# A change to a kernel

A Trainium2 kernel in raw Bass. Each change is traced through the code before it is run; then its result is given, and at the end why.

## The inputs

From the reference program:

~~~python
kernel_name = 'mk_recurrent_d1_jaxref_r4_57a778'
~~~

The reference program's inputs, by name, type and shape:

~~~text
L0_attn_x: float32 [16, 512, 256]
L0_attn_ln0_w: float32 [256]
L0_attn_ln0_b: float32 [256]
L0_attn_ln1_w: float32 [256]
L0_attn_ln1_b: float32 [256]
L0_attn_ln2_w: float32 [256]
L0_attn_ln2_b: float32 [256]
L0_attn_time_decay: float32 [256]
L0_attn_time_first: float32 [256]
L0_attn_tmk: float32 [256]
L0_attn_tmv: float32 [256]
L0_attn_tmr: float32 [256]
L0_attn_Wk: float32 [256, 256]
L0_attn_Wv: float32 [256, 256]
L0_attn_Wr: float32 [256, 256]
L0_attn_Wo: float32 [256, 256]
L0_attn_cmk: float32 [256]
L0_attn_cmr: float32 [256]
L0_attn_Wfk: float32 [1024, 256]
L0_attn_Wfr: float32 [256, 256]
L0_attn_Wfv: float32 [256, 1024]
L0_ffn_Wg: float32 [256, 8]
L0_ffn_W1: float32 [8, 256, 512]
L0_ffn_W2: float32 [8, 512, 256]
~~~

## The kernel

This version passes the check below. Parts that the changes do not touch are left out, as marked.

~~~python
from contextlib import ExitStack
import concourse.bass as bass
from concourse import mybir
F32 = mybir.dt.float32
I32 = mybir.dt.int32
ALU = mybir.AluOpType
ACT = mybir.ActivationFunctionType
# ... lines 8 to 17 stand in the diff
        self.eng, self.sem, self.per_run, self.run, self.waited = eng, sem, per_run, run, waited
        self.k = 0
    def then(self, ins):
        ins.then_inc(self.sem, 1)
        self.k += 1
        return self.k
    def wait(self, k=None):
        self.eng.wait_ge(self.sem, self.run * self.per_run + (self.k if k is None else k))
        if not isinstance(self.run, int):
            self.eng.sem_inc(self.waited)
    def end(self):
        assert self.k == self.per_run, (self.k, self.per_run)
def rwkv_times_moe(nc, x, xT, vec, ln0_w, ln0_b, WkT, WvT, WrT, WoT, WfkT, WfrT, WfvT, Wg, W1, W2,
                   consts, tile_iota, token_ids, pad_rows, sorted_list, xs_rows, out):
    T, C = x.shape
    SEQ = 512
    NB = T // SEQ
    CH = C // P
    J = SEQ // P
    NTILE = T // P
    HID = WfkT.shape[1]
    HC = HID // P
    E, _, F = W1.shape
    FK = F // P
    CAP = max(1, T // E)
# ... lines 43 to 51 stand in the diff
        def sem(name):
            return ctx.enter_context(nc.semaphore(name))
        s_ring = sb("s_ring", [P, 4 * J * C])
        vecs = sb("vecs", [P, CH, len(PARAMS)])
        V = {n: i for i, n in enumerate(PARAMS)}
        wneg = sb("wneg", [P, CH])
        uneg = sb("uneg", [P, CH])
        w0_bc = sb("w0_bc", [P, C])
        b0_bc = sb("b0_bc", [P, C])
        cst = sb("cst", [P, 5, P])
        ident, esum, eprefix, prefix, ones = (cst[:, i, :] for i in range(5))
        stats0 = sb("stats0", [P, NTILE, 2])
        info = sb("info", [P, NTILE, 4])
        place = sb("place", [P, NTILE], I32)
        expert_at = sb("expert_at", [1, NT], I32)
        stats_cur = sb("stats_cur", [P, J, 2])
# ... lines 68 to 73 stand in the diff
        cf2 = sb("cf2", [P, 2, J])
        lnw1 = sb("lnw1", [P, 2, J])
        lnw2 = sb("lnw2", [P, 2, J])
        minus_half = sb("minus_half", [P, NTILE])
        ARENA = 33800
        arena = sb("arena", [P, ARENA])
        at = [0]
        def part(n):
            at[0] += n
            assert at[0] <= ARENA
            return arena[:, at[0] - n:at[0]]
        first_dead = at[0]
        mixA = part(3 * CH * SEQ).rearrange("p (m c t) -> p m c t", m=3, c=CH)
        dmix = part(CH * SEQ).rearrange("p (c t) -> p c t", c=CH)
# ... lines 88 to 93 left out
        pp = part(SEQ + 1)
        aa = part(SEQ + 1)
        bb = part(SEQ + 1)
        att = part(CH * SEQ).rearrange("p (c t) -> p c t", c=CH)
        hT = part(CH * (SEQ + 1)).rearrange("p (c t) -> p c t", c=CH)
        moe_end = at[0]
        hn = part(J * C).rearrange("p (j c) -> p j c", j=J)
        x_in = part(J * C).rearrange("p (j c) -> p j c", j=J)
# ... lines 102 to 104 left out
        wk, wv, wr, wo, wfr = (part(CH * C).rearrange("p (k n) -> p k n", k=CH) for _ in range(5))
        wfk = part(CH * HID).rearrange("p (k n) -> p k n", k=CH)
        wfv = part(HC * C).rearrange("p (k n) -> p k n", k=HC)
        DESK = 10240
        desk = sb("desk", [P, DESK])
        xa = [desk[:, i * 1024:(i + 1) * 1024].rearrange("p (j c) -> p j c", j=J) for i in range(2)]
        xta = [desk[:, 2048 + i * 1024:3072 + i * 1024].rearrange("p (k t) -> p k t", k=CH) for i in range(2)]
        ra = 4096
        NE = NTILE * E
# ... lines 114 to 118 left out
        logits, probs, work, pexp, selT, oneT, win, mask8 = (routing() for _ in range(8))
        small = routing(8 * NTILE)
        mvA = routing(2 * NTILE)
        wg_sb = routing(CH * E)
        wgc = routing(CH * E)
        erev = routing(E)
        gate = routing(NTILE)
        reset = routing(NE)
        ids_sb = routing(NTILE).bitcast(I32)
        tiny = routing(64)
# ... lines 129 to 133 left out
        def ring(n, depth):
            rc[0] += n * depth
            assert rc[0] <= moe_end
            return [arena[:, rc[0] - n * (d + 1):rc[0] - n * d] for d in range(depth)]
        rows = ring(2 * C, RING)
        xn_t = ring(C, 2)
        xnT = [a.rearrange("p (k t) -> p k t", k=CH) for a in ring(C, 2)]
        w1_t = [a.rearrange("p (k f) -> p k f", k=CH) for a in ring(CH * F, 2)]
        hT_t = [a.rearrange("p (f t) -> p f t", f=FK) for a in ring(F, 2)]
        th_t = ring(C, 2)
        out_t = ring(C, RING)
        list_sb = sb("list_sb", [P, NT, 4], I32)
        row_idx = [sb(f"row_idx{i}", [P, 1], I32) for i in range(RING)]
        info_t = [sb(f"info_t{i}", [P, 4], I32) for i in range(RING)]
        psT = ctx.enter_context(nc.psum_tensor("psT", [P, 2, 512], F32))
# ... lines 149 to 156 stand in the diff
        h1_ready mix1_step mix1_done proj_done kvr_ready wkv_step pre_done exp_done att_done o_done
        x2_done ln2_step ln2_stats cf2_ready hn2_ready tr2_done h2_ready mix2_step mix2_done
        kf_done relu_done sq_done fr_done sigf_done kv_done s_done s_step rstd1_step rstd2_step
# ... lines 160 to 162 left out
        S = {n: sem(n) for n in names}
        def tile_row(b):
            return s_ring[:, ds((b & 3) * (J * C), J * C)]
        def wait_run(eng, s, value):
            eng.wait_ge(s, value)
            if not isinstance(value, int):
                eng.sem_inc(S["waited"])
        xT_k = xT.rearrange("(k p) t -> p k t", p=P)
        xrows = x.rearrange("(n p) c -> p n c", p=P)
        xs_store = xs_rows.rearrange("(n p) c -> p n c", p=P)
        y_ps = [psM[:, 2, 0:C], psR[:, 0:C]]
        def steps(eng, step):
            for t in range(-3, RING):
                step(t, t % RING, t // RING)
            with eng.Fori(1, NT // RING - 1) as g:
                for i in range(RING):
                    step(RING * g + i, i, g)
            for t in range(NT - RING, NT):
                step(t, t % RING, t // RING)
# ... lines 182 to 210 stand in the diff
                wait_run(sp, S["x0_ready"], b)
                wait_run(sp, S["x_out"], b * 16)
            def store_s(b):
# ... lines 214 to 223 stand in the diff
                wait_run(sp, S["s_out"], (b - 3) * 16)
                load_x(b)
                store_s(b - 3)
            sp.wait_ge(S["routed"], 1)
            for e in range(E):
                sp.dma_start(w2_sb.rearrange("p (e k f) -> p e k f", e=E, k=FK)[:, e],
                             W2[e].rearrange("(k p) f -> p k f", p=P)).then_inc(S["w2_in"], 16)
            store_s(NB - 3)
            sp.wait_ge(S["mix2_done"], 2 * NB)
            for e in range(E):
                sp.dma_start(w1_sb.rearrange("p (e k f) -> p e k f", e=E, k=CH)[:, e],
                             W1[e].rearrange("(k p) f -> p k f", p=P)).then_inc(S["w1_in"], 16)
            store_s(NB - 2)
            sp.wait_ge(S["list_scattered"], 16 * NTILE)
            sp.dma_start(list_sb[:].rearrange("p n w -> p (n w)"),
                         sorted_list.rearrange("(p n) w -> p (n w)", p=P)).then_inc(S["list_in"], 16)
            store_s(NB - 1)
        @block.gpsimd
# ... lines 242 to 276 stand in the diff
                st = Steps(pool, S[step], 2, b, S["waited"])
                wait_run(pool, S[stats], b + 1)
                pool.tensor_scalar(lnw[:, 0], mv[:, :, 1], EPS, 1.0, ALU.add, ALU.mult)
                st.then(pool.tensor_scalar(lnw[:, 1], mv[:, :, 0], -1.0, 0.0, ALU.mult, ALU.add))
                st.wait()
                st.then(pool.tensor_tensor(cf[:, 0], lnw[:, 0], minus_half[:, 0:J], ALU.pow))
                st.wait()
                pool.tensor_tensor(cf[:, 1], lnw[:, 1], cf[:, 0], ALU.mult).then_inc(S[ready], 1)
                st.end()
            def rstd1(b):
                rstd(b, "ln1_stats", mv1, lnw1, cf1, "rstd1_step", "cf1_ready")
            def rstd2(b):
                rstd(b, "ln2_stats", mv2, lnw2, cf2, "rstd2_step", "cf2_ready")
            def round_(b, listing=False, ahead=True):
                if ahead:
                    rstd1(b + 1)
# ... lines 293 to 300 stand in the diff
                round_(b, True)
            round_(NB - 1, True, False)
            add_to_list(NB)
# ... lines 304 to 313 left out
            pool.wait_ge(S["mix2_done"], 2 * NB)
# ... lines 315 to 318 left out
            pool.wait_ge(S["x_out"], 16 * NB)
            pool.wait_ge(S["s_out"], 16 * NB)
            for t in range(RING):
                gather(t, t)
            with pool.Fori(0, NT // RING - 1) as g:
# ... lines 324 to 328 left out
            for i in range(RING):
                pool.wait_ge(S[f"rows_out{i}"], 16 * (NT // RING))
        @block.scalar
# ... lines 332 to 339 stand in the diff
                if not (isinstance(b, int) and b < 2):
                    wait_run(act, S["tr2_done"], b - 1)
                for j in range(J):
                    ins = act.activation(hn[:, j], x_in[:, j], ACT.Identity,
                                         scale=stats_cur[:, j, 0:1], bias=stats_cur[:, j, 1:2])
                ins.then_inc(S["x0_ready"], 1)
            def norm(b, cf, cf_ready, ready):
                wait_run(act, S[cf_ready], b + 1)
                xs = tile_row(b)
                for j in range(J):
                    ins = act.activation(hn[:, j], xs[:, j * C:(j + 1) * C], ACT.Identity,
                                         scale=cf[:, 0, j:j + 1], bias=cf[:, 1, j:j + 1])
                ins.then_inc(S[ready], 1)
            def affine(b, tr_done, w, bias, ready):
                wait_run(act, S[tr_done], b + 1)
                for c in range(CH):
                    act.activation(hT[:, c, 1:SEQ + 1], psT[:, c, :], ACT.Identity,
                                   scale=vecs[:, c, V[w]:V[w] + 1], bias=vecs[:, c, V[bias]:V[bias] + 1]
                                   ).then_inc(S[ready], 1)
# ... lines 359 to 380 left out
            def exps(b, c):
                act.wait_ge(S["pre_done"], b * CH + (c + 1))
                act.activation(E1[c], E1[c], ACT.Exp).then_inc(S["exp_done"], 1)
                act.activation(E2[c], E2[c], ACT.Exp, scale=-1.0).then_inc(S["exp_done"], 1)
# ... lines 385 to 397 left out
                                   ACT.Tanh, scale=0.5).then_inc(S["sigf_done"], 1)
            def relus(b, lo, hi):
                for h in range(lo, hi):
# ... lines 401 to 407 stand in the diff
                if ffn:
                    relus(b - 1, 2, 4)
                exps(b, 1)
# ... lines 411 to 416 stand in the diff
                    sigmoid_fr(b - 1)
                if ahead:
                    norm1(b + 1)
                    affine1(b + 1)
                norm2(b)
                affine2(b)
                if ahead:
                    take_kvr(b + 1)
            norm0(0)
            norm1(0)
# ... lines 427 to 433 stand in the diff
            square(NB - 1, HC - 1)
            sigmoid_fr(NB - 1)
            def xn(t, i, g):
# ... lines 437 to 441 left out
                act.activation(xn_t[i % 2], rows[i][:, 0:C], ACT.Identity, scale=nf[:, 2:3], bias=nf[:, 3:4]
# ... lines 443 to 460 left out
                if not isinstance(t, int) or t >= 0:
                    tanh(t, i)
# ... lines 463 to 498 stand in the diff
                    ins = pe.matmul(psR[:, 1:2], eprefix, tiny[:, 6:7], start=True, stop=True)
                elif point == 1:
                    for j in range(J):
                        ins = pe.transpose(psR[:, j * P:(j + 1) * P], oneT[:, j * P:(j + 1) * P], ident)
                elif point == 2:
                    ins = pe.matmul(psR[:], prefix, pexp, start=True, stop=True)
                else:
                    ins = pe.matmul(psR[:], ones, pexp, start=True, stop=True)
                ins.then_inc(S["route_pe"], 1)
            nothing = lambda b, point: None
            def turn(b, ready, done):
                wait_run(pe, S[ready], b + 1)
# ... lines 511 to 514 left out
            def turn1(b):
                if not (isinstance(b, int) and b < 2):
                    wait_run(pe, S["h2_ready"], CH * b - CH)
                turn(b, "hn1_ready", "tr1_done")
            def turn2(b):
                wait_run(pe, S["h1_ready"], CH * b + 2 * CH) if not (isinstance(b, int) and b == NB - 1) else None
                turn(b, "hn2_ready", "tr2_done")
            def project(b):
                for m, w in enumerate((wk, wv, wr)):
                    pe.wait_ge(S["mix1_done"], 3 * b + (m + 1))
                    for c in range(CH):
                        u = m * CH + c
                        if u >= 3:
                            pe.wait_ge(S["kvr_ready"], b * (3 * CH) + (u - 2))
                        elif not (isinstance(b, int) and b == 0):
                            if u == 0:
                                wait_run(pe, S["kvr_ready"], b * (3 * CH))
                                if not (isinstance(b, int) and b == 1):
                                    wait_run(pe, S["sigf_done"], 2 * b - 2)
                            else:
                                wait_run(pe, S["x2_done"], b)
                        for k in range(CH):
                            ins = pe.matmul(psM[:, u % 3, :], w[:, k, c * P:(c + 1) * P], mixA[:, m, k, :],
                                            start=(k == 0), stop=(k == CH - 1))
                        ins.then_inc(S["proj_done"], 1)
# ... lines 540 to 549 left out
            def hidden(b, extra, rnd):
                wait_run(pe, S["mix2_done"], 2 * b + 1)
                for h in range(HC):
                    if h < 3:
                        if isinstance(b, int) and b == NB - 1:
                            pe.wait_ge(S["x2_done"], NB)
                            pe.wait_ge(S["sigf_done"], 2 * NB - 2)
# ... lines 557 to 584 left out
            def round_(b, extra, ffn=True, ahead=True):
                if ffn:
                    hidden(b - 1, extra, b)
                    receptance(b - 1)
                    extra(b, 1)
                    channel_out(b - 1, 0)
                    channel_out(b - 1, 1)
                else:
                    extra(b, 0)
                    extra(b, 1)
                project_out(b)
                if ahead:
                    turn1(b + 1)
                extra(b, 2)
                if ffn:
                    channel_out(b - 1, 2)
                    channel_out(b - 1, 3)
                turn2(b)
# ... lines 603 to 616 stand in the diff
            receptance(NB - 1)
            for j in range(J):
                channel_out(NB - 1, j)
            def turn_x(t, i):
# ... lines 621 to 623 left out
                for k in range(CH):
                    ins = pe.transpose(psT[:, i % 2, k * P:(k + 1) * P], xn_t[i % 2][:, k * P:(k + 1) * P], ident)
# ... lines 626 to 635 left out
            def mlp_out(t, i):
# ... lines 637 to 641 left out
                for f in range(FK):
                    ins = pe.matmul(y_ps[i % 2], hT_t[i % 2][:, f, :], w2_sb[:, ds(w + f * C, C)],
# ... lines 644 to 651 left out
                    mlp_out(t, i)
            pe.wait_ge(S["w2_in"], 16 * E)
# ... lines 654 to 736 stand in the diff
                    st.then(v.tensor_tensor(t_f, t_f, kept, ALU.max))
                st.wait()
# ... lines 739 to 752 stand in the diff
                assert R.k == R_COUNTS, R.k
                R.then(v.tensor_tensor_scan(win, ones[:, 0:1].to_broadcast([P, SEQ]), work, 0.0, ALU.mult, ALU.add))
            def select():
                v.wait_ge(S["route_pe"], 1)
                R.then(v.tensor_scalar(tiny[:, 7:8], psR[:, 0:1], -1.0, float(CAP), ALU.mult, ALU.add))
                R.wait()
                R.then(v.tensor_tensor(tiny[:, 8:9], tiny[:, 7:8], psR[:, 1:2], ALU.subtract))
                R.wait()
                R.then(v.scalar_tensor_tensor(win, win, tiny[:, 8:9], work, ALU.is_le, ALU.mult))
                R.wait()
                R.then(v.tensor_tensor(oneT, oneT, win, ALU.add))
                assert R.k == R_SEL, R.k
# ... lines 765 to 795 left out
            def place_tokens():
# ... lines 797 to 832 left out
                R.then(v.scalar_tensor_tensor(place[:], sm(4), float(NT), sm(5), ALU.mult, ALU.add))
                R.then(v.tensor_scalar(info[:, :, 1:2].rearrange("p t o -> p (t o)"), gate, 0.5, None, ALU.mult))
                tw3 = tw[0:1, :].rearrange("p (n e) -> p n e", e=E)
                R.then(v.tensor_tensor(tw3, iota_sb[0:1, :].rearrange("p (n o) -> p n o", o=1).to_broadcast([1, NT, E]),
                                       c8(3)[0:1, :].rearrange("p (o e) -> p o e", o=1).to_broadcast([1, NT, E]), ALU.is_ge))
                R.wait()
                R.then(v.tensor_reduce(win[0:1, 0:NT], tw3, AX_X, ALU.add))
                R.wait()
                R.then(v.tensor_scalar(expert_at[:], win[0:1, 0:NT], float(E - 1), float(CH * F), ALU.min, ALU.mult))
                R.wait()
                v.tensor_copy(tiny[:, 60:61], tiny[:, 0:1]).then_inc(S["routed"], 1)
                R.end()
            nothing = lambda b, point: None
            def list_part(b):
# ... lines 847 to 855 stand in the diff
                    wait_run(v, S["x0_ready"], b)
                v.tensor_copy(stats_cur[:].rearrange("p j s -> p (j s)"),
                              stats0[:].rearrange("p t s -> p (t s)")[:, ds(b * (2 * J), 2 * J)]
                              ).then_inc(S["fetched"], 1)
            def moments(b, mv, st, ready):
                xs = tile_row(b)
                for j in range(J):
                    ins = v.bn_stats(bnst[:, j], xs[:, j * C:(j + 1) * C])
                st.then(ins)
                st.wait()
                for j in range(J):
                    ins = v.bn_aggr(mv[:, j], bnst[:, j])
                ins.then_inc(S[ready], 1)
            def embed(b):
                st = Steps(v, S["embed_step"], 3, b, S["waited"])
# ... lines 871 to 878 left out
            def mix(b, ready, step, outs, done):
                st = Steps(v, S[step], 1, b, S["waited"])
                for c in range(CH):
                    v.wait_ge(S[ready], CH * b + (c + 1))
# ... lines 883 to 936 left out
            def wkv(b, extra):
                st = Steps(v, S["wkv_step"], 14, b, S["waited"])
# ... lines 939 to 946 left out
            def residual1(b):
                st = Steps(v, S["ln2_step"], 1, b, S["waited"])
# ... lines 949 to 954 left out
            def residual2(b):
                st = Steps(v, S["s_step"], 1, b, S["waited"])
# ... lines 957 to 963 left out
                st.end()
            def round_(b, extra, ffn=True, ahead=True, listing=False):
                if ahead:
                    fetch(b + 1)
                wkv(b, extra)
                if ahead:
                    embed(b + 1)
                extra(b, 2)
                residual1(b)
                if ahead:
                    mix1(b + 1)
                extra(b, 3)
                if ffn:
                    residual2(b - 1)
# ... lines 978 to 990 stand in the diff
            round_(NB - 1, nothing, ahead=False, listing=True)
            list_part(NB)
            residual2(NB - 1)
            def take_index(t, i):
                src = list_sb[:, t, 0:1] if isinstance(t, int) else list_sb[:, ds(t, 1), 0:1].rearrange("p n w -> p (n w)")
                v.tensor_copy(row_idx[i][:], src).then_inc(S["idx_ready"], 1)
            def take_info(t, i, g):
                if not (isinstance(t, int) and t < RING):
                    wait_run(v, S[f"rows_out{i}"], g * 16)
                src = list_sb[:, t, :] if isinstance(t, int) else list_sb[:, ds(t, 1), :].rearrange("p n w -> p (n w)")
                v.tensor_copy(info_t[i][:], src).then_inc(S["info_ready"], 1)
            def mlp_input(t, i):
                src = expert_at[0:1, t:t + 1] if isinstance(t, int) else expert_at[0:1, ds(t, 1)]
# ... lines 1004 to 1010 left out
            def combine(t, i, g):
                st = Steps(v, S["combine_step"], 2, t, S["waited"])
# ... lines 1013 to 1019 left out
                v.tensor_tensor(out_t[i], th, rows[i][:, 0:C], ALU.add).then_inc(S["combined"], 1)
# ... lines 1021 to 1037 left out
def kernel(**inputs):
# ... lines 1039 to 1043 left out
    T, C = x.shape
    E = a["L0_ffn_Wg"].shape[1]
    names = dict(ln1_w="ln1_w", ln1_b="ln1_b", ln2_w="ln2_w", ln2_b="ln2_b", decay="time_decay",
                 first="time_first", tmk="tmk", tmv="tmv", tmr="tmr", cmk="cmk", cmr="cmr")
    p = np.arange(P)
    same = p[:, None] % E == p[None, :] % E
    consts = np.concatenate([
# ... lines 1051 to 1077 left out
~~~

## The check

Each version is built for the chip and then run in the instruction-level simulator with its race detector on. The run must end, and the outputs must be finite and agree with the reference within bounds. A version can fail by a data race, a semaphore race, a deadlock, NaN or inf, wrong values, a read of memory that it has not written, or a refusal by the build. The simulator fills memory that was never written with NaN and refuses most reads of bytes that still belong to an earlier tile.

## Change 1, to the kernel above

~~~diff
--- before.py
+++ after.py
@@ -8,10 +8,12 @@
 AX_X = mybir.AxisListType.X
 ds = bass.ds
 P = 128
-BIT_ROUNDS = 8
-LIST_ROUND = BIT_ROUNDS + 1
+ROUTER_ROUNDS = 3
+BIT_ROUND = 4
+SELECT_ROUND = BIT_ROUND + 7
+LIST_ROUND = SELECT_ROUND + 1
 RING = 6
-R_PEXP, R_COUNTS, R_SEL, R_ONEHOT, R_KEPT, R_ALL = 7, 10, 15, 27, 28, 51
+R_PEXP, R_COUNTS, R_SEL, R_ONEHOT, R_KEPT, R_ALL = 9, 13, 18, 30, 31, 54
 PARAMS = ["ln1_w", "ln1_b", "ln2_w", "ln2_b", "decay", "first", "tmk", "tmv", "tmr", "cmk", "cmr"]
 class Steps:
     def __init__(self, eng, sem, per_run, run, waited):
@@ -43,9 +45,9 @@
     EPS = 1e-5
     NT = sorted_list.shape[0] // P
     NCH = NTILE // J
-    LT = NTILE // (NB - LIST_ROUND + 1)
+    LT = -(-NTILE // (NB - LIST_ROUND + 1))
     assert CH == 2 and J == 4 and E * NCH == P and NT >= NTILE + E - 1 and NT % RING == 0
-    assert LT * (NB - LIST_ROUND + 1) == NTILE and 4 * BIT_ROUNDS >= 30
+    assert NB == 4 * (ROUTER_ROUNDS + 1) and BIT_ROUND == ROUTER_ROUNDS + 1
     with ExitStack() as ctx:
         def sb(name, shape, dt=F32):
             return ctx.enter_context(nc.sbuf_tensor(name, shape, dt))
@@ -68,6 +70,8 @@
         place_cur = sb("place_cur", [P, LT], I32)
         info_cur = sb("info_cur", [P, LT, 4], I32)
         bnst = sb("bnst", [P, J, 6])
+        bnst0 = sb("bnst0", [P, J, 6])
+        mv0 = sb("mv0", [P, J, 2])
         mv1 = sb("mv1", [P, J, 2])
         mv2 = sb("mv2", [P, J, 2])
         cf1 = sb("cf1", [P, 2, J])
@@ -149,8 +153,8 @@
         psM = ctx.enter_context(nc.psum_tensor("psM", [P, 3, 512], F32))
         psKV = ctx.enter_context(nc.psum_tensor("psKV", [P, 2, 512], F32))
         psR = ctx.enter_context(nc.psum_tensor("psR", [P, 512], F32))
-        names = """waited params_in consts_in xa_in0 xa_in1 xta_in0 xta_in1 weights_in wg_in halved
-        a_step a_stats logits_done logits_kept wg_mean wg_ready decay_exp pool_const
+        names = """waited params_in ident_in consts_in xa_in0 xa_in1 xta_in0 xta_in1 weights_in proj_w_in wg_in halved
+        a_step a_stats logits_done logits_kept wg_mean wg_ready decay_exp pool_const columns_set
         var_ready pow_ready bit_step bit_counted bit_summed route_step route_pe route_exp_in route_exp_out
         probs_turned routed pads_out list_cur list_scattered list_in w1_in w2_in
         x_in x_out s_out fetched x0_ready embed_step ln1_stats cf1_ready hn1_ready tr1_done
@@ -182,29 +186,40 @@
         block = ctx.enter_context(nc.Block())
         @block.sync
         def _(sp):
+            def load_tokens(n):
+                if n >= 2:
+                    sp.wait_ge(S["a_stats"], n - 1)
+                sp.dma_start(xa[n % 2], xrows[:, n * J:(n + 1) * J, :]).then_inc(S[f"xa_in{n % 2}"], 16)
+            def load_channels(n):
+                if n >= 2:
+                    sp.wait_ge(S["logits_done"], n - 1)
+                sp.dma_start(xta[n % 2], xT_k[:, :, n * SEQ:(n + 1) * SEQ]).then_inc(S[f"xta_in{n % 2}"], 16)
+            def load_weights(ready, *pairs):
+                for w_sb, w_dram in pairs:
+                    sp.dma_start(w_sb, w_dram.rearrange("(k p) n -> p k n", p=P)).then_inc(S[ready], 16)
+            load_tokens(0)
+            load_tokens(1)
+            sp.dma_start(x_in, xrows[:, 0:J, :]).then_inc(S["x_in"], 16)
             sp.dma_start(vecs[:], vec.rearrange("(c p) n -> p c n", p=P)).then_inc(S["params_in"], 16)
+            sp.dma_start(w0_bc[:], ln0_w.partition_broadcast(P)).then_inc(S["params_in"], 16)
+            sp.dma_start(b0_bc[:], ln0_b.partition_broadcast(P)).then_inc(S["params_in"], 16)
+            load_tokens(2)
+            load_tokens(3)
+            sp.dma_start(cst[:], consts[:, 0:5 * P].rearrange("p (i q) -> p i q", i=5)).then_inc(S["ident_in"], 16)
+            load_weights("proj_w_in", (wk, WkT), (wv, WvT), (wr, WrT))
             sp.dma_start(wg_sb.rearrange("p (k e) -> p k e", k=CH),
                          Wg.rearrange("(k p) e -> p k e", p=P)).then_inc(S["wg_in"], 16)
-            sp.dma_start(cst[:], consts[:, 0:5 * P].rearrange("p (i q) -> p i q", i=5)).then_inc(S["consts_in"], 16)
+            load_channels(0)
+            load_channels(1)
+            load_weights("weights_in", (wo, WoT), (wfv, WfvT), (wfk, WfkT), (wfr, WfrT))
             sp.dma_start(erev, consts[:, 5 * P:5 * P + E]).then_inc(S["consts_in"], 16)
             sp.dma_start(iota_sb[0:1, :], tile_iota).then_inc(S["consts_in"], 16)
             sp.dma_start(ids_sb, token_ids).then_inc(S["consts_in"], 16)
-            sp.dma_start(w0_bc[:], ln0_w.partition_broadcast(P)).then_inc(S["params_in"], 16)
-            sp.dma_start(b0_bc[:], ln0_b.partition_broadcast(P)).then_inc(S["params_in"], 16)
-            for i in range(2):
-                sp.dma_start(xa[i], xrows[:, i * J:(i + 1) * J, :]).then_inc(S[f"xa_in{i}"], 16)
-                sp.dma_start(xta[i], xT_k[:, :, i * SEQ:(i + 1) * SEQ]).then_inc(S[f"xta_in{i}"], 16)
-            with sp.Fori(1, NB // 2) as g:
-                for i in range(2):
-                    sp.wait_ge(S["a_stats"], 2 * g + (i - 1))
-                    sp.dma_start(xa[i], xrows[:, ds(g * (2 * J) + i * J, J), :]).then_inc(S[f"xa_in{i}"], 16)
-                    sp.wait_ge(S["logits_done"], 2 * g + (i - 1))
-                    sp.dma_start(xta[i], xT_k[:, :, ds(g * (2 * SEQ) + i * SEQ, SEQ)]).then_inc(S[f"xta_in{i}"], 16)
-            for w_sb, w_dram in ((wk, WkT), (wv, WvT), (wr, WrT), (wo, WoT), (wfr, WfrT), (wfk, WfkT), (wfv, WfvT)):
-                sp.dma_start(w_sb, w_dram.rearrange("(k p) n -> p k n", p=P)).then_inc(S["weights_in"], 16)
             sp.dma_start(sorted_list, pad_rows).then_inc(S["pads_out"], 16)
             def load_x(b):
                 sp.dma_start(x_in, xrows[:, ds(b * J, J), :]).then_inc(S["x_in"], 16)
+                store_x(b)
+            def store_x(b):
                 wait_run(sp, S["x_in"], b * 16 + 16)
                 sp.dma_start(xs_store[:, ds(b * J, J), 0:C], x_in).then_inc(S["x_out"], 16)
             def x_free(b):
@@ -214,10 +229,17 @@
                 wait_run(sp, S["s_done"], b + 1)
                 sp.dma_start(xs_store[:, ds(b * J, J), C:2 * C],
                              tile_row(b).rearrange("p (j c) -> p j c", j=J)).then_inc(S["s_out"], 16)
-            load_x(0)
-            for b in (1, 2, 3):
-                x_free(b)
-                load_x(b)
+            store_x(0)
+            for b in range(ROUTER_ROUNDS):
+                x_free(b + 1)
+                load_x(b + 1)
+                for n in range(4 * b + 2, 4 * b + 6):
+                    if b or n >= 4:
+                        load_tokens(n)
+                    load_channels(n)
+            for n in (NB - 2, NB - 1):
+                load_tokens(n)
+                load_channels(n)
             store_s(0)
             with sp.Fori(4, NB) as b:
                 x_free(b)
@@ -242,35 +264,38 @@
         def _(pool):
             pool.memset(minus_half[:], -0.5).then_inc(S["pool_const"], 1)
             pool.wait_ge(S["pool_const"], 1)
-            st = Steps(pool, S["pow_ready"], 8, 0, S["waited"])
             mv = mvA.rearrange("p (n s) -> p n s", s=2)
-            mean, var = mv[:, :, 0], mv[:, :, 1]
             sv = small.rearrange("p (k n) -> p k n", n=NTILE)
-            pool.wait_ge(S["var_ready"], 1)
-            st.then(pool.tensor_scalar(sv[:, 0], var, EPS, 1.0, ALU.add, ALU.mult))
-            st.wait()
-            st.then(pool.tensor_tensor(info[:, :, 2], sv[:, 0], minus_half[:], ALU.pow))
-            st.wait()
-            pool.tensor_tensor(sv[:, 1], var, info[:, :, 2], ALU.mult)
-            st.then(pool.tensor_scalar(sv[:, 2], mean, -1.0, 0.0, ALU.mult, ALU.add))
-            st.wait()
-            st.then(pool.tensor_tensor(sv[:, 3], sv[:, 1], info[:, :, 2], ALU.mult))
-            st.wait()
-            st.then(pool.tensor_scalar(sv[:, 4], sv[:, 3], EPS, 1.0, ALU.add, ALU.mult))
-            st.wait()
-            st.then(pool.tensor_tensor(sv[:, 5], sv[:, 4], minus_half[:], ALU.pow))
-            st.wait()
-            st.then(pool.tensor_tensor(stats0[:, :, 0], sv[:, 5], info[:, :, 2], ALU.mult))
-            st.wait()
-            pool.tensor_tensor(stats0[:, :, 1], sv[:, 2], stats0[:, :, 0], ALU.mult)
-            st.then(pool.tensor_tensor(info[:, :, 3], sv[:, 2], info[:, :, 2], ALU.mult))
-            st.end()
+            def norm_scales(g):
+                st = Steps(pool, S["pow_ready"], 8, g, S["waited"])
+                n = slice(g * 4 * J, (g + 1) * 4 * J)
+                mean, var, half = mv[:, n, 0], mv[:, n, 1], minus_half[:, n]
+                scale0, offset0, r, offset = stats0[:, n, 0], stats0[:, n, 1], info[:, n, 2], info[:, n, 3]
+                pool.wait_ge(S["a_step"], 8 * g + 8)
+                st.then(pool.tensor_scalar(sv[:, 0, n], var, EPS, 1.0, ALU.add, ALU.mult))
+                st.wait()
+                st.then(pool.tensor_tensor(r, sv[:, 0, n], half, ALU.pow))
+                st.wait()
+                pool.tensor_tensor(sv[:, 1, n], var, r, ALU.mult)
+                st.then(pool.tensor_scalar(sv[:, 2, n], mean, -1.0, 0.0, ALU.mult, ALU.add))
+                st.wait()
+                st.then(pool.tensor_tensor(sv[:, 3, n], sv[:, 1, n], r, ALU.mult))
+                st.wait()
+                st.then(pool.tensor_scalar(sv[:, 4, n], sv[:, 3, n], EPS, 1.0, ALU.add, ALU.mult))
+                st.wait()
+                st.then(pool.tensor_tensor(sv[:, 5, n], sv[:, 4, n], half, ALU.pow))
+                st.wait()
+                st.then(pool.tensor_tensor(scale0, sv[:, 5, n], r, ALU.mult))
+                st.wait()
+                pool.tensor_tensor(offset0, sv[:, 2, n], scale0, ALU.mult)
+                st.then(pool.tensor_tensor(offset, sv[:, 2, n], r, ALU.mult))
+                st.end()
             def add_to_list(b):
                 n = b - LIST_ROUND + 1
                 wait_run(pool, S["list_cur"], n)
                 if isinstance(b, int) and b == LIST_ROUND:
                     pool.wait_ge(S["pads_out"], 16)
-                for j in range(LT):
+                for j in range(NTILE - (n - 1) * LT if b is NB else LT):
                     pool.indirect_dma_start(sorted_list[:, :], bass.IndirectOffsetOnAxis(place_cur[:, j:j + 1], axis=0),
                                             info_cur[:, j, :], None).then_inc(S["list_scattered"], 16)
             def rstd(b, stats, mv, lnw, cf, step, ready):
@@ -293,8 +318,12 @@
                 rstd2(b)
                 if listing:
                     add_to_list(b)
+            norm_scales(0)
             rstd1(0)
-            with pool.Fori(0, LIST_ROUND) as b:
+            for b in range(ROUTER_ROUNDS):
+                round_(b)
+                norm_scales(b + 1)
+            with pool.Fori(ROUTER_ROUNDS, LIST_ROUND) as b:
                 round_(b)
             round_(LIST_ROUND, True)
             with pool.Fori(LIST_ROUND + 1, NB - 1) as b:
@@ -332,8 +361,6 @@
         def _(act):
             act.wait_ge(S["params_in"], 48)
             act.activation(wneg[:], vecs[:, :, V["decay"]], ACT.Exp).then_inc(S["decay_exp"], 1)
-            act.wait_ge(S["route_exp_in"], 1)
-            act.activation(probs, logits, ACT.Exp).then_inc(S["route_exp_out"], 1)
             def norm0(b):
                 wait_run(act, S["fetched"], b + 1)
                 wait_run(act, S["x_in"], 16 * b + 16)
@@ -401,7 +428,7 @@
                     relu(b, h)
                     if h:
                         square(b, h - 1)
-            def round_(b, ffn, ahead):
+            def round_(b, ffn, ahead, softmax=False):
                 if ffn:
                     relus(b - 1, 0, 2)
                 exps(b, 0)
@@ -411,6 +438,9 @@
                 if ffn:
                     relus(b - 1, 4, HC)
                     square(b - 1, HC - 1)
+                if softmax:
+                    act.wait_ge(S["route_exp_in"], 1)
+                    act.activation(probs, logits, ACT.Exp).then_inc(S["route_exp_out"], 1)
                 if ahead:
                     norm0(b + 1)
                 if ffn:
@@ -427,7 +457,10 @@
             affine1(0)
             take_kvr(0)
             round_(0, False, True)
-            with act.Fori(1, NB - 1) as b:
+            with act.Fori(1, ROUTER_ROUNDS) as b:
+                round_(b, True, True)
+            round_(ROUTER_ROUNDS, True, True, softmax=True)
+            with act.Fori(BIT_ROUND, NB - 1) as b:
                 round_(b, True, True)
             round_(NB - 1, True, False)
             relus(NB - 1, 0, HC)
@@ -463,36 +496,35 @@
             steps(act, step)
         @block.tensor
         def _(pe):
-            pe.wait_ge(S["consts_in"], 64)
-            pe.wait_ge(S["wg_in"], 16)
-            for k in range(CH):
-                ins = pe.matmul(psR[:, 0:E], ones, wg_sb[:, k * E:(k + 1) * E], start=(k == 0), stop=(k == CH - 1))
-            ins.then_inc(S["wg_mean"], 1)
-            pe.wait_ge(S["wg_ready"], 1)
-            def router(g, first):
-                for i in range(2):
-                    pe.wait_ge(S[f"xta_in{i}"], g * 16 + 16)
-                    if not first:
-                        wait_run(pe, S["logits_kept"], 2 * g + (i - 1))
+            def router_weights():
+                pe.wait_ge(S["wg_in"], 16)
+                for k in range(CH):
+                    ins = pe.matmul(psR[:, 0:E], ones, wg_sb[:, k * E:(k + 1) * E], start=(k == 0), stop=(k == CH - 1))
+                ins.then_inc(S["wg_mean"], 1)
+                pe.wait_ge(S["wg_ready"], 1)
+            def router(n, q, g):
+                pe.wait_ge(S[f"xta_in{q % 2}"], g * 16 + 16)
+                if not (isinstance(n, int) and n < 4):
+                    wait_run(pe, S["logits_kept"], n - 3)
+                for j in range(J):
+                    for k in range(CH):
+                        ins = pe.matmul(psR[:, (q * J + j) * E:(q * J + j + 1) * E], xta[q % 2][:, k, j * P:(j + 1) * P],
+                                        wgc[:, k * E:(k + 1) * E], start=(k == 0), stop=(k == CH - 1))
+                ins.then_inc(S["logits_done"], 1)
+            def router_point(b, point):
+                router(b * 4 + (4 + point), point, b * 2 + (2 + point // 2))
+            def sum_bit(b, point):
+                pe.wait_ge(S["bit_counted"], (b - BIT_ROUND) * 4 + (point + 3))
+                pe.matmul(psR[:, 0:1], esum, tiny[:, 4:5], start=True, stop=True).then_inc(S["bit_summed"], 1)
+            def softmax(b, point):
+                if point == 1:
+                    pe.wait_ge(S["route_step"], R_PEXP)
                     for j in range(J):
-                        for k in range(CH):
-                            ins = pe.matmul(psKV[:, i, j * E:(j + 1) * E], xta[i][:, k, j * P:(j + 1) * P],
-                                            wgc[:, k * E:(k + 1) * E], start=(k == 0), stop=(k == CH - 1))
-                    ins.then_inc(S["logits_done"], 1)
-            router(0, True)
-            with pe.Fori(1, NB // 2) as g:
-                router(g, False)
-            pe.wait_ge(S["route_step"], R_PEXP)
-            for j in range(J):
-                ins = pe.transpose(psT[:, 0, j * P:(j + 1) * P], pexp[:, j * P:(j + 1) * P], ident)
-            ins.then_inc(S["probs_turned"], 1)
-            def sum_bit(b, point):
-                k = b * 4 + point
-                pe.wait_ge(S["bit_counted"], k + 1)
-                pe.matmul(psR[:, 0:1], esum, tiny[:, 4:5], start=True, stop=True).then_inc(S["bit_summed"], 1)
+                        ins = pe.transpose(psR[:, j * P:(j + 1) * P], pexp[:, j * P:(j + 1) * P], ident)
+                    ins.then_inc(S["probs_turned"], 1)
+                elif point >= 2:
+                    sum_bit(b, point)
             def route(b, point):
-                if b != BIT_ROUNDS:
-                    return
                 pe.wait_ge(S["route_step"], (R_COUNTS, R_SEL, R_ONEHOT, R_KEPT)[point])
                 if point == 0:
                     pe.matmul(psR[:, 0:1], esum, tiny[:, 5:6], start=True, stop=True)
@@ -603,14 +635,22 @@
                 if ahead:
                     project(b + 1)
                 extra(b, 3)
+            pe.wait_ge(S["ident_in"], 16)
+            turn1(0)
+            pe.wait_ge(S["proj_w_in"], 48)
+            project(0)
+            router_weights()
+            for n in range(4):
+                router(n, n, n // 2)
             pe.wait_ge(S["halved"], 1)
-            turn1(0)
-            project(0)
-            round_(0, sum_bit, ffn=False)
-            with pe.Fori(1, BIT_ROUNDS) as b:
+            round_(0, router_point, ffn=False)
+            with pe.Fori(1, ROUTER_ROUNDS) as b:
+                round_(b, router_point)
+            round_(ROUTER_ROUNDS, softmax)
+            with pe.Fori(BIT_ROUND, SELECT_ROUND) as b:
                 round_(b, sum_bit)
-            round_(BIT_ROUNDS, route)
-            with pe.Fori(BIT_ROUNDS + 1, NB - 1) as b:
+            round_(SELECT_ROUND, route)
+            with pe.Fori(LIST_ROUND, NB - 1) as b:
                 round_(b, nothing)
             round_(NB - 1, nothing, ahead=False)
             hidden(NB - 1, nothing, NB)
@@ -654,83 +694,92 @@
             steps(pe, step)
         @block.vector
         def _(v):
-            v.wait_ge(S["decay_exp"], 1)
-            v.tensor_scalar(wneg[:], wneg[:], -1.0, None, ALU.mult)
-            v.tensor_scalar(uneg[:], vecs[:, :, V["first"]], -1.0, None, ALU.mult)
-            v.wait_ge(S["wg_mean"], 1)
-            for k in range(CH):
-                ins = v.scalar_tensor_tensor(wgc[:, k * E:(k + 1) * E], psR[:, 0:E], -1.0 / C,
-                                             wg_sb[:, k * E:(k + 1) * E], ALU.mult, ALU.add)
-            ins.then_inc(S["wg_ready"], 1)
+            v.memset(hT[:, :, 0:1], 0.0)
+            v.memset(pp[:, 0:1], -1e38)
+            v.memset(aa[:, 0:1], 0.0)
+            v.memset(bb[:, 0:1], 0.0).then_inc(S["columns_set"], 1)
+            v.wait_ge(S["columns_set"], 1)
+            def prepare():
+                v.wait_ge(S["decay_exp"], 1)
+                v.tensor_scalar(wneg[:], wneg[:], -1.0, None, ALU.mult)
+                v.tensor_scalar(uneg[:], vecs[:, :, V["first"]], -1.0, None, ALU.mult)
+                v.wait_ge(S["weights_in"], 16 * 4)
+                v.tensor_scalar(wo.rearrange("p k n -> p (k n)"), wo.rearrange("p k n -> p (k n)"), 0.5, None, ALU.mult)
+                v.tensor_scalar(wfv.rearrange("p k n -> p (k n)"), wfv.rearrange("p k n -> p (k n)"), 0.5, None,
+                                ALU.mult).then_inc(S["halved"], 1)
+                v.wait_ge(S["halved"], 1)
+            def router_weights():
+                v.wait_ge(S["wg_mean"], 1)
+                for k in range(CH):
+                    ins = v.scalar_tensor_tensor(wgc[:, k * E:(k + 1) * E], psR[:, 0:E], -1.0 / C,
+                                                 wg_sb[:, k * E:(k + 1) * E], ALU.mult, ALU.add)
+                ins.then_inc(S["wg_ready"], 1)
             def statistics(b, i, g):
                 st = Steps(v, S["a_step"], 2, b, S["waited"])
-                v.wait_ge(S[f"xa_in{i}"], g * 16 + 16)
+                wait_run(v, S[f"xa_in{i}"], g * 16 + 16)
                 for j in range(J):
-                    ins = v.bn_stats(bnst[:, j], xa[i][:, j])
+                    ins = v.bn_stats(bnst0[:, j], xa[i][:, j])
                 ins.then_inc(S["a_stats"], 1)
                 wait_run(v, S["a_stats"], b + 1)
                 for j in range(J):
-                    ins = v.bn_aggr(mv1[:, j], bnst[:, j])
+                    ins = v.bn_aggr(mv0[:, j], bnst0[:, j])
                 st.then(ins)
                 st.wait()
-                st.then(v.tensor_copy(mvA[:, ds(b * (2 * J), 2 * J)], mv1[:].rearrange("p j s -> p (j s)")))
+                st.then(v.tensor_copy(mvA[:, ds(b * (2 * J), 2 * J)], mv0[:].rearrange("p j s -> p (j s)")))
                 st.wait()
                 st.end()
-            def keep_logits(b, i):
-                wait_run(v, S["logits_done"], b + 1)
-                v.tensor_copy(logits[:, ds(b * (J * E), J * E)], psKV[:, i, 0:J * E]).then_inc(S["logits_kept"], 1)
-            with v.Fori(0, NB // 2) as g:
-                for i in range(2):
-                    statistics(2 * g + i, i, g)
-                for i in range(2):
-                    keep_logits(2 * g + i, i)
-            v.tensor_copy(info[:, :, 0:1].rearrange("p t o -> p (t o)").bitcast(I32), ids_sb)
-            v.memset(reset, 1.0).then_inc(S["var_ready"], 1)
-            v.wait_ge(S["weights_in"], 16 * 7)
-            v.tensor_scalar(wo.rearrange("p k n -> p (k n)"), wo.rearrange("p k n -> p (k n)"), 0.5, None, ALU.mult)
-            v.tensor_scalar(wfv.rearrange("p k n -> p (k n)"), wfv.rearrange("p k n -> p (k n)"), 0.5, None,
-                            ALU.mult).then_inc(S["halved"], 1)
+            def keep_logits(n, q):
+                wait_run(v, S["logits_done"], n + 4)
+                v.tensor_copy(logits[:, ds(n * (J * E), J * E)], psR[:, q * J * E:(q + 1) * J * E]
+                              ).then_inc(S["logits_kept"], 1)
+            def router_point(b, point):
+                statistics(b * 4 + (4 + point), point % 2, b * 2 + (2 + point // 2))
+                keep_logits(b * 4 + point, point)
             R = Steps(v, S["route_step"], R_ALL, 0, S["waited"])
             te = lambda a: a.rearrange("p (t e) -> p t e", e=E)
             et = lambda a: a.rearrange("p (e t) -> p e t", e=E)
             over_e = lambda a: a.rearrange("p (t o) -> p t o", o=1).to_broadcast([P, NTILE, E])
             sm = lambda k: small[:, k * NTILE:(k + 1) * NTILE]
-            v.wait_ge(S["logits_kept"], NB)
-            v.wait_ge(S["var_ready"], 1)
-            R.then(v.memset(et(reset)[:, :, 0], 0.0))
-            v.wait_ge(S["pow_ready"], 8)
-            R.then(v.tensor_tensor(te(logits), te(logits), info[:, :, 2:3].to_broadcast([P, NTILE, E]), ALU.mult))
-            R.wait()
-            R.then(v.tensor_reduce(sm(6), te(logits), AX_X, ALU.max))
-            R.wait()
-            v.tensor_tensor(te(logits), te(logits), over_e(sm(6)), ALU.subtract).then_inc(S["route_exp_in"], 1)
-            v.wait_ge(S["route_exp_out"], 1)
-            R.then(v.tensor_reduce(sm(7), te(probs), AX_X, ALU.add))
-            R.wait()
-            R.then(v.reciprocal(sm(6), sm(7)))
-            R.wait()
-            R.then(v.tensor_tensor(te(probs), te(probs), over_e(sm(6)), ALU.mult))
-            R.wait()
-            R.then(v.tensor_copy(pexp.rearrange("p (j t e) -> p j t e", j=J, e=E),
-                                 probs.rearrange("p (t j e) -> p j t e", j=J, e=E)))
-            assert R.k == R_PEXP
-            v.wait_ge(S["probs_turned"], 1)
-            R.then(v.tensor_copy(selT, psT[:, 0, :]))
-            R.wait()
-            v.memset(hT[:, :, 0:1], 0.0)
-            v.memset(pp[:, 0:1], -1e38)
-            v.memset(aa[:, 0:1], 0.0)
-            R.then(v.memset(bb[:, 0:1], 0.0))
-            R.wait()
+            def scores():
+                v.wait_ge(S["logits_done"], NB)
+                R.then(v.tensor_copy(logits[:, (NB - 4) * J * E:NB * J * E], psR[:, 0:4 * J * E]))
+                v.wait_ge(S["logits_kept"], NB - 4)
+                v.wait_ge(S["consts_in"], 48)
+                v.tensor_copy(info[:, :, 0:1].rearrange("p t o -> p (t o)").bitcast(I32), ids_sb)
+                R.then(v.memset(reset, 1.0))
+                R.wait()
+                R.then(v.memset(et(reset)[:, :, 0], 0.0))
+                v.wait_ge(S["pow_ready"], 32)
+                R.then(v.tensor_tensor(te(logits), te(logits), info[:, :, 2:3].to_broadcast([P, NTILE, E]), ALU.mult))
+                R.wait()
+                R.then(v.tensor_reduce(sm(6), te(logits), AX_X, ALU.max))
+                R.wait()
+                v.tensor_tensor(te(logits), te(logits), over_e(sm(6)), ALU.subtract).then_inc(S["route_exp_in"], 1)
+            def probabilities():
+                v.wait_ge(S["route_exp_out"], 1)
+                R.then(v.tensor_reduce(sm(7), te(probs), AX_X, ALU.add))
+                R.wait()
+                R.then(v.reciprocal(sm(6), sm(7)))
+                R.wait()
+                R.then(v.tensor_tensor(te(probs), te(probs), over_e(sm(6)), ALU.mult))
+                R.wait()
+                R.then(v.tensor_copy(pexp.rearrange("p (j t e) -> p j t e", j=J, e=E),
+                                     probs.rearrange("p (t j e) -> p j t e", j=J, e=E)))
+                assert R.k == R_PEXP, R.k
+            def turned_probabilities():
+                v.wait_ge(S["probs_turned"], 1)
+                R.then(v.tensor_copy(selT, psR[:]))
+                R.wait()
             t_f, bit, cand, kept, cnt = (tiny[:, k:k + 1] for k in range(5))
             def try_bit(b, point):
-                st = Steps(v, S["bit_step"], 3 * 4, b, S["waited"])
-                st.k = 3 * point
-                if isinstance(b, int) and b == 0 and point == 0:
+                bits = 2 + point
+                st = Steps(v, S["bit_step"], 3 * 4, b - BIT_ROUND, S["waited"])
+                st.k = 3 * bits
+                if isinstance(b, int) and b == ROUTER_ROUNDS and point == 2:
                     st.then(v.memset(t_f, 0.0))
                     st.then(v.memset(bit.bitcast(I32), 1 << 29))
                 else:
-                    wait_run(v, S["bit_summed"], b * 4 + point)
+                    wait_run(v, S["bit_summed"], (b - BIT_ROUND) * 4 + bits)
                     v.tensor_scalar(bit.bitcast(I32), bit.bitcast(I32), 1, None, ALU.logical_shift_right)
                     st.then(v.scalar_tensor_tensor(kept, psR[:, 0:1], float(CAP), cand, ALU.is_ge, ALU.mult))
                     st.wait()
@@ -739,14 +788,23 @@
                 st.then(v.tensor_tensor(cand.bitcast(I32), t_f.bitcast(I32), bit.bitcast(I32), ALU.bitwise_or))
                 st.wait()
                 v.tensor_scalar(work, selT, cand, None, ALU.is_ge, ALU.add, accum_out=cnt).then_inc(S["bit_counted"], 1)
+            def softmax(b, point):
+                if point < 3:
+                    (scores, probabilities, turned_probabilities)[point]()
+                if point >= 2:
+                    try_bit(b, point)
             def route(b, point):
-                if b == BIT_ROUNDS:
+                if b == SELECT_ROUND:
                     (count_ties, select, choose, keep_prefix)[point]()
-                elif b == BIT_ROUNDS + 1 and point == 0:
+                elif b == LIST_ROUND and point == 0:
                     place_tokens()
             def count_ties():
-                v.wait_ge(S["bit_summed"], 4 * BIT_ROUNDS)
-                v.wait_ge(S["bit_counted"], 4 * BIT_ROUNDS)
+                v.wait_ge(S["bit_summed"], 30)
+                v.wait_ge(S["bit_counted"], 30)
+                R.then(v.scalar_tensor_tensor(kept, psR[:, 0:1], float(CAP), cand, ALU.is_ge, ALU.mult))
+                R.wait()
+                R.then(v.tensor_tensor(t_f, t_f, kept, ALU.max))
+                R.wait()
                 v.tensor_scalar(oneT, selT, t_f, None, ALU.is_gt, ALU.add, accum_out=tiny[:, 5:6])
                 R.then(v.tensor_scalar(work, selT, t_f, None, ALU.is_equal, ALU.add, accum_out=tiny[:, 6:7]))
                 R.wait()
@@ -847,9 +905,10 @@
                 n = b - LIST_ROUND
                 if not (isinstance(b, int) and b == LIST_ROUND):
                     wait_run(v, S["list_scattered"], n * (16 * LT))
-                v.tensor_copy(place_cur[:], place[:, ds(n * LT, LT)])
-                v.tensor_copy(info_cur[:].rearrange("p t w -> p (t w)"),
-                              info[:].rearrange("p t w -> p (t w)")[:, ds(n * (4 * LT), 4 * LT)].bitcast(I32)
+                size = NTILE - n * LT if b is NB else LT
+                v.tensor_copy(place_cur[:, 0:size], place[:, ds(n * LT, size)])
+                v.tensor_copy(info_cur[:].rearrange("p t w -> p (t w)")[:, 0:4 * size],
+                              info[:].rearrange("p t w -> p (t w)")[:, ds(n * (4 * LT), 4 * size)].bitcast(I32)
                               ).then_inc(S["list_cur"], 1)
             def fetch(b):
                 if not (isinstance(b, int) and b == 0):
@@ -978,13 +1037,22 @@
                 mix2(b)
                 if listing:
                     list_part(b)
+            for n in range(4):
+                statistics(n, n % 2, n // 2)
+            v.wait_ge(S["pow_ready"], 8)
             fetch(0)
             embed(0)
             mix1(0)
-            round_(0, try_bit, ffn=False)
-            with v.Fori(1, BIT_ROUNDS) as b:
+            prepare()
+            router_weights()
+            round_(0, router_point, ffn=False)
+            with v.Fori(1, ROUTER_ROUNDS) as b:
+                round_(b, router_point)
+            v.wait_ge(S["pow_ready"], 16)
+            round_(ROUTER_ROUNDS, softmax)
+            with v.Fori(BIT_ROUND, SELECT_ROUND) as b:
                 round_(b, try_bit)
-            round_(BIT_ROUNDS, route)
+            round_(SELECT_ROUND, route)
             round_(LIST_ROUND, route, listing=True)
             with v.Fori(LIST_ROUND + 1, NB - 1) as b:
                 round_(b, nothing, listing=True)
~~~

### Trace

**Step 1. Hunks, in order.**
- Constants: rounds 3/4/11/12 and the R_* counts.
- LT becomes a ceiling; the asserts change.
- New SBUF buffers `bnst0`, `mv0`; new semaphores `ident_in`, `proj_w_in`, `columns_set`.
- Sync: loads reordered and unrolled, interleaved with `x_in` loads.
- Pool: `norm_scales(g)` per 16 tiles; a short last list part; split loops.
- Scalar: router Exp moves into round 3.
- Tensor: the router uses `psR` inside rounds 0–2, probability transposes go to `psR`, bit sums start in round 3.
- Vector: columns set first, `prepare`, statistics and logits by point, `scores`/`probabilities`/`turned_probabilities`, shifted bits, a last bit in `count_ties`, partial `list_part`.

**Step 2. Shapes.** `E * NCH == P` with NCH = NB, and `NB == 4 * (ROUTER_ROUNDS + 1)` = 16, give E = 8, NTILE = 64, SELECT_ROUND 11, LIST_ROUND 12. LT = ceil(64/5) = 13. Parts come at b = 12, 13, 14, 15, 16: four of 13, then `NTILE - n * LT` = 64-52 = 12. `b is NB` is met only by the direct calls with NB. Scatters total 64, matching `16 * NTILE`. The SBUF growth is a few hundred bytes.

**Step 3. R counts.** `scores` makes copy 1, reset 2, zero 3, multiply 4, max 5; `probabilities` reaches 9 = R_PEXP. `selT` is 10, the two new ops in `count_ties` are 11 and 12, and the tie mask is 13 = R_COUNTS. Later constants all shift by three, like the old ones from 10. They agree.

**Step 4. Bits.** At b = 3, point 2: run = -1, `st.k` = 12, so the base is -12+12 = 0. Two memsets and `cand` make 3. Point 3: `st.k` = 15, base 3, waiting `bit_summed` ≥ -4+5 = 1. Round 4, point 0: base 6, waiting 2. Round 10, point 3: `bits` = 5, so it waits 24+5 = 29 and counts number 30. PE `sum_bit(3, 2)` waits -4+5 = 1; the last one waits 24+6 = 30. From `1 << 29`, thirty bits end at bit 0. Does the thirtieth verdict get lost? No: `count_ties` waits 30 and applies `kept` and the max.

**Step 5. Router in `psR`.** Block n uses columns 32q to 32q+31 with q = n%4. Do PE writes meet vector reads in that bank? `keep_logits(n)` waits `logits_done` ≥ n+4, and `router(n+4)` waits `logits_kept` ≥ n+1. Each read thus falls between two PE writes. Round 0, point 0: keep(0) after routers 0–3, then router(4). Round 2, point 3: keep(11), then router(15). `scores` waits 16 and copies columns 0:128 as blocks 12–15. The PSUM page says a starting matmul clears bits, not data, over the bank; each k=0,1 pair finishes before the next start, so older columns survive.

After that, the transposes wait `R_PEXP`, the `selT` copy waits `probs_turned`, and the first bit sum waits a count issued after `R.wait()`. The wg mean is read before `wg_ready`, and router(0) follows it. No overlap found.

**Step 6. Startup order.** SP issues tokens 0 and 1, `x_in`, params; token 2 waits `a_stats` 1. Vector statistics need only `xa_in`, so SP advances. Pool `norm_scales(0)` waits `a_step` 8, met by four blocks of two. Vector waits `pow_ready` 8, then fetch and embed.

`embed(0)` and `mix1(0)` now precede the `decay_exp` wait; are `w0_bc` and `vecs` loaded? ACT waits `params_in` 48 first, and `x0_ready` and `h1_ready` come from later ACT instructions. The order of `embed` on `x0_ready` lies in left-out lines, but `fetch` and the ACT line `ins.then_inc(S["x0_ready"], 1)` show the handoff; `mix` prints its wait on `h1_ready`.

PE `project(0)` waits `proj_w_in` 48. wo, wfv, wfk, wfr total 64 on `weights_in`; vector waits 64 before `halved`, and PE waits `halved` before round 0. `wneg` and `uneg` precede the self-wait on `halved`. `cst` is covered by `ident_in` for PE, and for the vector use of `ones` through later PE semaphores; erev, iota and ids by `consts_in` 48.

**Step 7. Can SP, PE and vector block each other?** Loop b=0: `x_free(1)` needs `x0_ready` 1, available. channels(2) needs `logits_done` 1, from router(0), whose own load was issued earlier. tokens(5) needs `a_stats` 4; channels(5) needs `logits_done` 4, from router(3), which precedes the `halved` wait.

Loop b=1 begins at `x0_ready` 2, reached by `norm0(1)`, which needs nothing later than wkv points 0 and 1 of round 0; these use only blocks 4 and 5. Round 1 starts with tokens 8 and 9 accounted for. Loop b=2 repeats this with `x0_ready` 3, and tokens(14) needs 13, met at round 2 point 0. No cycle.

**Step 8. Normalisation groups.** Fetches 1–3 read blocks 0–3 (group 0). `fetch(4)` follows the wait for 16. Blocks 5 and up come after `scores` waits 32. Group g waits 8g+8, and eight increments are made per group. `sm(6)` and `sm(7)` avoid Pool's slots 0–5. Separate `bnst0` and `mv0` keep Pool's reads of `mv1` untouched.

`scores` writes column 0 of `info` while Pool's `norm_scales(3)` may still write columns 2 and 3. Nothing orders those, yet the words differ, so no byte is shared.

**Step 9. The softmax round.** ACT waits `route_exp_in` after `exps(3, 1)` and the relus. Vector `scores` is point 0 and waits on nothing in ACT; `probabilities` is point 1 and waits `route_exp_out`. A cycle would arise if point 1 came before the vector work that raises `pre_done` to 2b+2. That part of `wkv` is left out, so its place cannot be shown. PE does nothing at point 0, so hidden can finish and feed ACT's relus; PE point 1 waits for R_PEXP after `receptance`, and ACT's softmax does not need that point. Vector point 2 waits PE point 1. The printed lines form no cycle.

**Step 10. Moved memsets and loops.** `hT`, `pp`, `aa` and `bb` first columns are set before any use, closed by `columns_set`. The DMA semaphores shared by several loads are waited at full totals; `xa_in` and `xta_in` have one load in flight per slot. Loops cover 0, 1–2, 3, 4–10, 11, 12, 13–14, 15 on vector and PE; Scalar and Pool cover the same range in their own splits.

**Step 11. Weighing.** No printed line leads to a failure. The riskiest new access is the shared `psR` bank, closed by `wait_run(v, S["logits_done"], n + 4)` against `wait_run(pe, S["logits_kept"], n - 3)`. The remaining doubts are the unseen place of point 1 in `wkv` and, less, the interleaved `info` columns. The forecast is a pass.

Verdict before the run: it passes the check (chance of passing: 77 in 100).

### Result

The version passed the check.

## Why change 1 passed

A near version failed with a semaphore race:

~~~text
SemaphoreRace: SP (I-73) increments semaphore 102:consts_in from 16 to 32 and is not ordered after PE (I-1699)'s wait for it >= 16, which can be met by SP (I-62) (incremented it to 16) and also by this update: on hardware the wait may pass after either.
~~~

From that version to this one (the hunks that bear on the fault; 3 others are left out):

~~~diff
--- before.py
+++ after.py
@@ -152,5 +154,5 @@
         psKV = ctx.enter_context(nc.psum_tensor("psKV", [P, 2, 512], F32))
         psR = ctx.enter_context(nc.psum_tensor("psR", [P, 512], F32))
-        names = """waited params_in consts_in xa_in0 xa_in1 xta_in0 xta_in1 weights_in proj_w_in wg_in halved
+        names = """waited params_in ident_in consts_in xa_in0 xa_in1 xta_in0 xta_in1 weights_in proj_w_in wg_in halved
         a_step a_stats logits_done logits_kept wg_mean wg_ready decay_exp pool_const columns_set
         var_ready pow_ready bit_step bit_counted bit_summed route_step route_pe route_exp_in route_exp_out
@@ -204,5 +206,5 @@
             load_tokens(2)
             load_tokens(3)
-            sp.dma_start(cst[:], consts[:, 0:5 * P].rearrange("p (i q) -> p i q", i=5)).then_inc(S["consts_in"], 16)
+            sp.dma_start(cst[:], consts[:, 0:5 * P].rearrange("p (i q) -> p i q", i=5)).then_inc(S["ident_in"], 16)
             load_weights("proj_w_in", (wk, WkT), (wv, WvT), (wr, WrT))
             sp.dma_start(wg_sb.rearrange("p (k e) -> p k e", k=CH),
@@ -634,5 +636,5 @@
                     project(b + 1)
                 extra(b, 3)
-            pe.wait_ge(S["consts_in"], 16)
+            pe.wait_ge(S["ident_in"], 16)
             turn1(0)
             pe.wait_ge(S["proj_w_in"], 48)
@@ -743,5 +745,5 @@
                 R.then(v.tensor_copy(logits[:, (NB - 4) * J * E:NB * J * E], psR[:, 0:4 * J * E]))
                 v.wait_ge(S["logits_kept"], NB - 4)
-                v.wait_ge(S["consts_in"], 64)
+                v.wait_ge(S["consts_in"], 48)
                 v.tensor_copy(info[:, :, 0:1].rearrange("p t o -> p (t o)").bitcast(I32), ids_sb)
                 R.then(v.memset(reset, 1.0))
~~~

The start-up reorder loads `cst` early so that PE can begin `turn1(0)`, while `erev`, `iota_sb` and `ids_sb` are loaded later. It could most easily have broken where PE waits for one load of a shared semaphore.

In the near version all four loads raised `consts_in` and PE waited `pe.wait_ge(S["consts_in"], 16)`. By the message, SP (I-62) takes it to 16 and SP (I-73) from 16 to 32, and PE's wait can be met by either. Likely I-62 is the `cst` load and I-73 the `erev` load. No SP wait makes the later loads follow PE's wait or the increment that it counts.

The rule is the message's, and the DMA page of the Trainium skill agrees: engines finish independently, so when DMAs in flight share a semaphore, another's early increments can fill the count. `turn1(0)` could then read `ident` before it has landed.

Here `cst` alone raises `ident_in` and PE waits 16, the whole total. `consts_in` keeps three loads and `v.wait_ge(S["consts_in"], 48)` waits for all. The same holds for `params_in` 48, `proj_w_in` 48 and `weights_in` `16 * 4`. The kernel before the change waited `consts_in` 64, all four loads, which protected it there. The other differing lines were not run apart.

The trace in hindsight. The forecast was right. Step 10 decided it with "waited at full totals", helped by step 6's `ident_in` line; neither said what sharing one semaphore with a partial count would do, and step 11 ranked the `psR` bank above it.

Step 10 is false in "13–14, 15 on vector and PE" with 12 apart: PE's `pe.Fori(LIST_ROUND, NB - 1)` runs 12–14 in one loop. Step 8 is off by one in "Fetches 1–3 read blocks 0–3": `fetch(b)` reads block b, so fetches 0–3 read them; its conclusion stands, since the wait for `pow_ready` 8 precedes `fetch(0)`.

Steps 7 and 9 rested on left-out lines of `wkv` for where points 0 and 1 stand, and step 6 on left-out lines of `embed`. The pass settles in the simulator the doubts about point 1 in `wkv` and the interleaved `info` columns; it settles nothing about the chip.

To carry over. When a reorder lets one engine start after only some of the DMA loads that shared a semaphore, check that every wait on it asks for the full total of the loads that can be in flight, that each load it does not count is ordered after the wait or after the increments it counts, or that the early load has its own semaphore.
